# A change to a kernel

A Trainium2 kernel in raw Bass. Each change is traced through the code before it is run; then its result is given, and at the end why.

## The inputs

From the reference program:

~~~python
kernel_name = 'mk_decoder_postln_d1_seqx_r4_7f9eba'
~~~

The reference program's inputs, by name, type and shape:

~~~text
x: float32 [32, 112, 256]
ctx_1024: float32 [32, 375, 256]
mask_BxSxS2_ff0: float32 [32, 112, 375]
L0_attn_norm1_w: float32 [256]
L0_attn_in_proj_w: float32 [1064, 256]
L0_attn_conv_w: float32 [544, 1, 4]
L0_attn_conv_b: float32 [544]
L0_attn_A_param: float32 [8, 16]
L0_attn_dt_bias: float32 [8]
L0_attn_D_skip: float32 [8]
L0_attn_out_proj_w: float32 [256, 512]
L0_attn_out_proj_b: float32 [256]
L0_attn_norm2_w: float32 [256]
L0_attn_fc1_w: float32 [1024, 256]
L0_attn_fc1_b: float32 [1024]
L0_attn_fc2_w: float32 [256, 1024]
L0_attn_fc2_b: float32 [256]
L0_xattn_ln_g: float32 [256]
L0_xattn_ln_b: float32 [256]
L0_xattn_cln_g: float32 [256]
L0_xattn_cln_b: float32 [256]
L0_xattn_Wq: float32 [256, 1024]
L0_xattn_Wkv: float32 [256, 128]
L0_xattn_Wout: float32 [1024, 256]
L0_xattn_W1: float32 [256, 2048]
L0_xattn_W2: float32 [1024, 256]
L0_ffn_w1: float32 [1024, 256]
L0_ffn_b1: float32 [1024]
L0_ffn_w2: float32 [256, 1024]
L0_ffn_b2: float32 [256]
~~~

## The kernel

This version passes the check below. Parts that the changes do not touch are left out, as marked.

~~~python
from contextlib import ExitStack
import numpy as np
import concourse.bass as bass
from concourse import mybir
FP32 = mybir.dt.float32
INT32 = mybir.dt.int32
FP16 = mybir.dt.float16
FP8 = mybir.dt.float8e4
ALU = mybir.AluOpType
ACT = mybir.ActivationFunctionType
B, S, D = 32, 112, 256
J = 375
GB = 4
NG = B // GB
T = GB * S
KD = D // 128
DIN, HM, NS, PH = 512, 8, 16, 64
KI = DIN // 128
NT = 3 + 2 * KI
TAPS = 4
Q = 16
NQ = S // Q
HALF = Q // 2
HID = 4 * D
KH = HID // 128
HA, DH = 16, 64
KA = HA * DH // 128
JT, JP = 3, 125
MAGIC = float(0x5F3759DF)
RMS_EPS, LN_EPS, BC_EPS = 1e-6, 1e-5, 1e-6
# ... lines 31 to 33 left out
    def __init__(self, sem, per, first=0, apart=None):
        self.sem, self.per, self.first, self.apart = sem, per, first, apart
    def value(self, i, k):
        return i * self.per + (k + self.first)
def hold(eng, count, i, k=0, apart=None):
    v = count.value(i, k)
    if isinstance(v, int) and v <= 0:
        return
    eng.wait_ge(count.sem, v)
    if apart is not None:
        eng.sem_inc(apart, 1)
RSQRT = 10
def rsqrt(dve, v, y, t, done, i, k):
    dve.tensor_scalar(y.bitcast(INT32), v.bitcast(INT32), -0.5, MAGIC, ALU.mult, ALU.add).then_inc(done.sem, 1)
    for step in range(3):
        hold(dve, done, i, k + 3 * step + 1)
        dve.tensor_tensor(t, y, y, ALU.mult).then_inc(done.sem, 1)
        hold(dve, done, i, k + 3 * step + 2)
        dve.scalar_tensor_tensor(out=t, in0=t, scalar=-0.5, in1=v, op0=ALU.mult, op1=ALU.mult).then_inc(done.sem, 1)
        hold(dve, done, i, k + 3 * step + 3)
        dve.scalar_tensor_tensor(out=y, in0=t, scalar=1.5, in1=y, op0=ALU.add, op1=ALU.mult).then_inc(done.sem, 1)
    hold(dve, done, i, k + RSQRT)
    return k + RSQRT
LN = 3 * GB + 1 + RSQRT
# ... lines 58 to 72 left out
def mixer(nc, ctx0, apart, X, ident, x_in, i_in, x_dram, w):
    ctx = ExitStack()
    with ctx:
        def sb(name, shape, dt=FP32):
            return ctx.enter_context(nc.sbuf_tensor(name, shape, dt))
        def count(name, per, first=0):
            return Count(ctx0.enter_context(nc.semaphore(name)), per, first, apart)
# ... lines 80 to 95 left out
        th = sb("m_th", [128, 2, T])
# ... lines 97 to 125 left out
        PS = ctx.enter_context(nc.psum_tensor("m_ps", [128, 8, 512], FP32))
# ... lines 127 to 140 left out
        a_th = count("a_th", 2 + 2 * KI)
        a_si = count("a_si", 2 + 2 * KI)
# ... lines 143 to 160 left out
        b_x1 = count("b_x1", 2 * 2)
        b_sq = count("b_sq", GB)
        b_nv = count("b_nv", 1 + RSQRT + GB)
        b_xt = count("b_xt", 1, 1)
        b_hn = count("b_hn", KD)
        b_f1 = count("b_f1", KH)
        b_gl = count("b_gl", KH, 1)
        b_f2 = count("b_f2", GB)
        b_r = count("b_r", 2 * 2)
        b_s = count("b_s", 2, 1)
        b_ln = count("b_ln", LN)
        block = ctx.enter_context(nc.Block())
        def bank(n):
            return PS[:, n, :]
        def blk(ap, l0, l1, step=1):
            return ap.rearrange("p c (k l) -> p c k l", l=Q)[:, :, :, l0:l1:step]
        @block.sync
        def _(sp):
            sp.dma_start(ident[:, :], w["ident"]).then_inc(i_in, 16)
            for dst, src in ((w_in[:, :, :], w["w_in"]), (cols[:, 0:33], w["cols"]), (cw[:, :, :], w["cw"]), (zg[0:S, 0:2, :], w["causal"])):
                sp.dma_start(dst, src).then_inc(s_w1.sem, 16)
            for dst, src in ((w_out[:, :, :], w["w_out"]), (bo[:, :], w["bo"]), (fc1[:, :, :], w["fc1"]), (fc2[:, :, :], w["fc2"]), (bf2[:, :], w["bf2"])):
                sp.dma_start(dst, src).then_inc(s_w2.sem, 16)
            with sp.Fori(1, NG) as i:
                hold(sp, x_in, i)
                sp.dma_start(X[:, bass.ds(i * GB, GB), :], x_dram[bass.ds(i * GB, GB), :, :].rearrange("b s d -> s b d")).then_inc(x_in.sem, 16)
        @block.tensor
        def _(pe):
            def turn_tokens(i):
                hold(pe, a_nv, i, 1 + RSQRT + GB)
                hold(pe, b_s, i - 1)
                for k in range(KD):
                    for b in range(GB):
                        last = pe.transpose(bank(6 + k)[:, b * S:(b + 1) * S], xs[:, b, k * 128:(k + 1) * 128], ident[0:S, 0:S])
                last.then_inc(a_xt.sem, 1)
            def in_tile(n, to):
                for k in range(KD):
                    last = pe.matmul(to, w_in[:, k, n * 128:(n + 1) * 128], xn[:, k, :], start=(k == 0), stop=(k == KD - 1))
                last.then_inc(a_proj.sem, 1)
            def dt_tile(i):
                hold(pe, a_xn, i, KD)
                in_tile(0, bank(6)[:, 0:T])
            def stage_a(i):
                hold(pe, b_mc, i)
                hold(pe, b_yt, i)
                for n in range(1, NT):
                    if n >= 5:
                        done, k = ((a_cv, 3), (a_cv, 6), (a_si, 3), (a_si, 4), (a_si, 5), (a_si, 6))[n - 5]
                        hold(pe, done, i, k)
                    in_tile(n, bank(n % 4)[:, 0:T])
                    if n == 6:
                        hold(pe, a_bsq, i, 2)
                        for c in range(2):
                            for b in range(GB):
                                last = pe.matmul(bank(5)[0:S, c * GB + b:c * GB + b + 1], th[:, c, b * S:(b + 1) * S], head0,
                                                 start=True, stop=True)
                        last.then_inc(a_bst.sem, 1)
                    if n == 9:
                        hold(pe, a_rr, i, 1 + RSQRT)
                        for c in range(2):
                            for b in range(GB):
                                last = pe.matmul(bank(4 + c)[:, b * S:(b + 1) * S], rr[:, c * GB + b:c * GB + b + 1].to_broadcast([S, 128]),
                                                 ident[0:S, 0:S], start=True, stop=True)
                            last.then_inc(a_bb.sem, 1)
            def turn_u(i):
                hold(pe, a_si, i, 2 + 2 * KI)
                for b in range(GB):
                    if b >= 2:
                        hold(pe, a_uTc, i, b - 1)
                    for k in range(KI):
                        last = pe.transpose(bank(b % 2)[0:S, k * 128:(k + 1) * 128], ua[:, k, b * S:(b + 1) * S], ident[:, :])
                    last.then_inc(a_uT.sem, 1)
            def stage_b1(i, more=True):
                hold(pe, a_Lm, i, 2 * HM)
                hold(pe, a_R, i, a_R.per)
                hold(pe, b_gl, i)
                hold(pe, a_uTc, i, GB)
                def scan_out(b):
                    hold(pe, b_mc, i, 2 * b + 2)
                    if b >= 2:
                        hold(pe, b_yt, i, KI * (b - 1))
                    for h in range(HM):
                        last = pe.matmul(bank(4 + b % 2)[PH * (h % 2):PH * (h % 2) + PH, (h // 2) * S:(h // 2 + 1) * S],
                                         uT[:, b, h * PH:(h + 1) * PH], MTs[:, b % 2, :, h, :], start=True, stop=True)
                    last.then_inc(b_y.sem, 1)
                for b in range(GB):
                    for half, blocks in enumerate((range(0, 4), range(4, NQ))):
                        if b >= 2:
                            hold(pe, b_mc, i, 2 * (b - 2) + half + 1)
                        for j in blocks:
                            for c in range(2):
                                last = pe.matmul(bank(2 * (b % 2) + half)[0:S, (j % 4) * 128:(j % 4 + 1) * 128],
                                                 Rb[:, c, b, j * S:(j + 1) * S], Lm[:, c, b * NQ + j, :, :],
                                                 start=(c == 0), stop=(c == 1))
                        last.then_inc(b_mt.sem, 1)
                    if more and b == 3:
                        dt_tile(i + 1)
                    if b >= 1:
                        scan_out(b - 1)
                    if more and b == 2:
                        turn_tokens(i + 1)
                scan_out(GB - 1)
            def out_project(i, more=True):
                hold(pe, b_s, i)
                if more:
                    hold(pe, a_abs, i + 1, 1)
                    hold(pe, a_rl, i + 1, 1)
                for b in range(GB):
                    hold(pe, b_yg, i, b + 1)
                    for k in range(KI):
                        last = pe.matmul(bank(6 + b // 2)[0:S, (b % 2) * D:(b % 2 + 1) * D], yg[:, k, b * S:(b + 1) * S], w_out[:, k, :],
                                         start=(k == 0), stop=(k == KI - 1))
                    last.then_inc(b_op.sem, 1)
            def hidden(i, more=True):
                hold(pe, b_nv, i, 1 + RSQRT + GB)
                for k in range(KD):
                    for b in range(GB):
                        last = pe.transpose(bank(6 + k)[:, b * S:(b + 1) * S], xs[:, b, k * 128:(k + 1) * 128], ident[0:S, 0:S])
                last.then_inc(b_xt.sem, 1)
                hold(pe, b_hn, i, KD)
                for n in range(KH):
                    if n == 2:
                        if more:
                            hold(pe, a_dB, i + 1, 2)
                        else:
                            hold(pe, b_yt, i, b_yt.per)
                    if n >= 4:
                        hold(pe, b_gl, i, n - 3)
                    for k in range(KD):
                        last = pe.matmul(bank(4 + (n + 2) % 4)[:, 0:T], fc1[:, k, n * 128:(n + 1) * 128], xn[:, k, :],
                                         start=(k == 0), stop=(k == KD - 1))
                    last.then_inc(b_f1.sem, 1)
            def down(i):
                hold(pe, b_gl, i, KH)
                for b in range(GB):
                    for k in range(KH):
                        last = pe.matmul(bank(6 + b // 2)[0:S, (b % 2) * D:(b % 2 + 1) * D], gl[:, k, b * S:(b + 1) * S], fc2[:, k, :],
                                         start=(k == 0), stop=(k == KH - 1))
                    last.then_inc(b_f2.sem, 1)
            pe.sem_inc(b_xt.sem, 1)
            pe.wait_ge(i_in, 16)
            pe.wait_ge(s_w1.sem, 64)
            pe.wait_ge(s_w2.sem, 80)
            pe.wait_ge(s_prep.sem, 1)
            pe.wait_ge(s_zero.sem, 5)
            turn_tokens(0)
            dt_tile(0)
            stage_a(0)
            turn_u(0)
            with pe.Fori(0, NG - 1) as g:
                stage_b1(g)
                out_project(g)
                stage_a(g + 1)
                hidden(g)
                turn_u(g + 1)
                down(g)
            stage_b1(NG - 1, more=False)
            out_project(NG - 1, more=False)
            hidden(NG - 1, more=False)
            down(NG - 1)
        @block.scalar
        def _(act):
            def square_sums(i, src, done, dst):
                for b in range(GB):
                    if b >= 2:
                        hold(act, done, i, b - 1)
                    act.activation(th[0:S, b % 2, 0:D], src(b), ACT.Square, accum_out=dst[:, b:b + 1]).then_inc(done.sem, 1)
            def squares_a(i):
                act.wait_ge(x_in.sem, x_in.value(i, 16))
                hold(act, a_nv, i)
                square_sums(i, lambda b: X[:, bass.ds(i * GB + b, 1), :].rearrange("p o d -> p (o d)"), a_sq, st[:, 0:4])
            def normed_a(i):
                hold(act, a_xt, i, 1)
                for k in range(KD):
                    act.activation(xn[:, k, :], bank(6 + k)[:, 0:T], ACT.Copy, scale=n1w[:, k:k + 1]).then_inc(a_xn.sem, 1)
            def squares_b(i):
                hold(act, b_x1, i, 4)
                square_sums(i, lambda b: x1[:, b, :], b_sq, st[:, 4:8])
            def step_parts(i):
                hold(act, a_proj, i, 1)
                hold(act, a_Lm, i)
                act.activation(ew, bank(6)[:, 0:T], ACT.Abs, bias=dtb).then_inc(a_abs.sem, 1)
                hold(act, a_abs, i, 1)
                act.activation(ew, ew, ACT.Exp, scale=-1.0).then_inc(a_abs.sem, 1)
            def tiles_a(i, more=True):
                def tap(c, n, dst):
                    hold(act, a_proj, i, n + 1)
                    act.activation(dst, bank(n % 4)[:, 0:T], ACT.Identity, scale=cw[:, c, TAPS - 1:TAPS], bias=conv_b[:, c:c + 1]).then_inc(a_tap.sem, 1)
                def tanh_half(m, src, ready, k):
                    hold(act, ready, i, k)
                    if m >= 2:
                        hold(act, a_si, i, m - 1)
                    act.activation(th[:, m % 2, :], src, ACT.Tanh, scale=0.5).then_inc(a_th.sem, 1)
                hold(act, a_L, i)
                tap(0, 1, BCa[:, 0, :])
                tap(1, 2, BCa[:, 1, :])
                tanh_half(0, BCa[:, 0, :], a_cv, 3)
                tanh_half(1, BCa[:, 1, :], a_cv, 6)
                for c in range(2):
                    hold(act, a_si, i, c + 1)
                    act.activation(th[:, c, :], BCa[:, c, :], ACT.Square).then_inc(a_bsq.sem, 1)
                hold(act, a_bst, i, 1)
                for m in range(KI):
                    tanh_half(2 + m, bank((3 + m) % 4)[:, 0:T], a_proj, 4 + m)
                hold(act, b_yt, i)
                for m in range(KI + 1):
                    if m == 3 and more:
                        normed_b(i - 1)
                    if m < KI:
                        tap(2 + m, 3 + KI + m, ua[:, m, :])
                    if m >= 1:
                        tanh_half(2 + KI + m - 1, ua[:, m - 1, :], a_cv, 6 + 3 * m)
            def turned_u(i):
                for b in range(GB):
                    hold(act, a_uT, i, b + 1)
                    act.activation(uT[:, b, :], bank(b % 2)[0:S, :], ACT.Copy).then_inc(a_uTc.sem, 1)
            def heads(i):
                hold(act, a_L, i, 2)
                hold(act, b_mt, i)
                for c in range(2):
                    for h in range(HM):
                        act.activation(Lm[:, c, :, h, :], Lp[:, c, :].rearrange("p (k l) -> p k l", l=Q), ACT.Copy,
                                       scale=hmask[:, h:h + 1]).then_inc(a_Lm.sem, 1)
            def normed_b(i):
                hold(act, b_xt, i, 1)
                for k in range(KD):
                    act.activation(xn[:, k, :], bank(6 + k)[:, 0:T], ACT.Copy, scale=n2w[:, k:k + 1]).then_inc(b_hn.sem, 1)
            def hidden(i):
                for n in range(KH):
                    hold(act, b_f1, i, n + 1)
                    act.activation(gl[:, n, :], bank(4 + (n + 2) % 4)[:, 0:T], ACT.Gelu_apprx_tanh, bias=fb1[:, n:n + 1]).then_inc(b_gl.sem, 1)
            act.dma_start(X[:, 0:GB, :], x_dram[0:GB, :, :].rearrange("b s d -> s b d")).then_inc(x_in.sem, 16)
            act.sem_inc(b_gl.sem, 1)
            act.wait_ge(s_acol.sem, 2)
            act.wait_ge(s_zero.sem, 5)
            act.wait_ge(s_w1.sem, 64)
            act.wait_ge(s_w2.sem, 80)
            act.activation(w_out[:, :, :], w_out[:, :, :], ACT.Copy, scale=0.25).then_inc(s_prep.sem, 1)
            squares_a(0)
            normed_a(0)
            step_parts(0)
            tiles_a(0, more=False)
            turned_u(0)
            heads(0)
            with act.Fori(0, NG - 1) as g:
                squares_a(g + 1)
                normed_a(g + 1)
                step_parts(g + 1)
                squares_b(g)
                tiles_a(g + 1)
                hidden(g)
                turned_u(g + 1)
                heads(g + 1)
            squares_b(NG - 1)
            normed_b(NG - 1)
            hidden(NG - 1)
        @block.vector
        def _(dve):
            def scaled_tokens(i, sums, done, src, dst, waits):
                v, y, t = st[:, 8:12], st[:, 12:16], st[:, 16:20]
                waits()
                dve.tensor_scalar(v, sums, 1.0 / D, RMS_EPS, ALU.mult, ALU.add).then_inc(done.sem, 1)
                hold(dve, done, i, 1)
                n = rsqrt(dve, v, y, t, done, i, 1)
                for b in range(GB):
                    dve.tensor_scalar(dst[:, b, :], src(b), y[:, b:b + 1], None, ALU.mult).then_inc(done.sem, 1)
            def tokens_a(i):
                def ready():
                    hold(dve, a_sq, i, GB)
                    hold(dve, b_xt, i - 1)
                scaled_tokens(i, st[:, 0:4], a_nv, lambda b: X[:, bass.ds(i * GB + b, 1), :].rearrange("p o d -> p (o d)"), xs, ready)
            def step_relu(i):
                hold(dve, a_abs, i, 1)
                hold(dve, a_Lm, i)
                dve.tensor_scalar(relu, bank(6)[:, 0:T], dtb, 0.0, ALU.add, ALU.max).then_inc(a_rl.sem, 1)
            def tiles_a(i, more=True):
                def taps(c, n, dst):
                    hold(dve, a_tap, i, c + 1)
                    src = bank(n % 4)[:, 0:T].rearrange("p (b s) -> p b s", s=S)
                    acc = dst.rearrange("p (b s) -> p b s", s=S)
                    for k in range(1, TAPS):
                        if k > 1:
                            hold(dve, a_cv, i, 3 * c + k - 1)
                        dve.scalar_tensor_tensor(out=acc[:, :, k:S], in0=src[:, :, 0:S - k], scalar=cw[:, c, TAPS - 1 - k:TAPS - k],
                                                       in1=acc[:, :, k:S], op0=ALU.mult, op1=ALU.add).then_inc(a_cv.sem, 1)
                def silu(m, src, dst):
                    hold(dve, a_th, i, m + 1)
                    dve.scalar_tensor_tensor(out=dst, in0=th[:, m % 2, :], scalar=1.0, in1=src, op0=ALU.add, op1=ALU.mult).then_inc(a_si.sem, 1)
                taps(0, 1, BCa[:, 0, :])
                taps(1, 2, BCa[:, 1, :])
                silu(0, BCa[:, 0, :], BCa[:, 0, :])
                silu(1, BCa[:, 1, :], BCa[:, 1, :])
                if more:
                    tokens_b(i - 1)
                for m in range(KI):
                    silu(2 + m, bank((3 + m) % 4)[:, 0:T], zg[:, m, :])
                hold(dve, a_bst, i, 1)
                v, y, t = st[:, 20:28], rr[:, :], st[:, 28:36]
                dve.tensor_scalar(v, bank(5)[0:S, 0:8], 4.0 * BC_EPS, None, ALU.add).then_inc(a_rr.sem, 1)
                hold(dve, a_rr, i, 1)
                rsqrt(dve, v, y, t, a_rr, i, 1)
                scale_bc(i)
                for m in range(KI + 1):
                    if m < KI:
                        taps(2 + m, 3 + KI + m, ua[:, m, :])
                    if m >= 1:
                        silu(2 + KI + m - 1, ua[:, m - 1, :], ua[:, m - 1, :])
            def softplus(i):
                hold(dve, a_abs, i, 2)
                hold(dve, a_R, i)
                dve.tensor_scalar(Rs[:, :], ew, LOG1P[10], None, ALU.mult).then_inc(a_dt.sem, 1)
                n = 1
                for c in range(9, -1, -1):
                    hold(dve, a_dt, i, n)
                    dve.scalar_tensor_tensor(out=Rs[:, :], in0=Rs[:, :], scalar=LOG1P[c], in1=ew, op0=ALU.add, op1=ALU.mult).then_inc(a_dt.sem, 1)
                    n += 1
                hold(dve, a_dt, i, n)
                dve.tensor_tensor(D2[:, 1, :], Rs[:, :], relu, ALU.add).then_inc(a_dt.sem, 1)
            def factors(i):
                n = 11
                hold(dve, a_dt, i, n + 1)
                dve.tensor_scalar(D2[:, 0, :], D2[:, 1, :], na_col, None, ALU.mult).then_inc(a_dt.sem, 1)
                hold(dve, a_dt, i, n + 2)
                dve.tensor_tensor(Rs[:, :], D2[:, 0, :], D2[:, 1, :], ALU.mult).then_inc(a_dt.sem, 1)
                hold(dve, a_dt, i, n + 3)
                dve.tensor_scalar(Rs[:, :], Rs[:, :], -1.0, 1.0, ALU.mult, ALU.add).then_inc(a_dt.sem, 1)
                hold(dve, a_dt, i, n + 4)
                dve.reciprocal(Rs[:, :], Rs[:, :]).then_inc(a_dt.sem, 1)
                hold(dve, a_dt, i, n + 5)
                for c in range(2):
                    dve.tensor_tensor(E2[:, c, :], D2[:, c, :], Rs[:, :], ALU.mult).then_inc(a_dt.sem, 1)
            def scale_bc(i):
                hold(dve, a_bb, i, 2)
                hold(dve, a_dt, i, a_dt.per)
                dve.tensor_tensor(BCa[:, 1, :], bank(5)[:, 0:T], BCa[:, 1, :], ALU.mult).then_inc(a_dB.sem, 1)
                dve.tensor_tensor(dB[:, :], bank(4)[:, 0:T], BCa[:, 0, :], ALU.mult).then_inc(a_dB.sem, 1)
                hold(dve, a_dB, i, 2)
                dve.tensor_tensor(dB[:, :], dB[:, :], D2[:, 1, :], ALU.mult).then_inc(a_dB.sem, 1)
            def left(i):
                hold(dve, a_ch, i, a_ch.per)
                hold(dve, a_dB, i, 3)
                hold(dve, a_Lm, i)
                cn = BCa[:, 1:2, :]
                for src, l0, l1 in ((Gb, 0, HALF), (Fb, HALF, Q)):
                    dve.tensor_tensor(blk(Lp[:, :, :], l0, l1)[:, ::-1], blk(src[:, :, :], l0, l1), blk(cn, l0, l1).to_broadcast([128, 2, GB * NQ, HALF]),
                                      ALU.mult).then_inc(a_L.sem, 1)
            def causal_part(i, b):
                for half, (j0, j1) in enumerate(((0, 4), (4, NQ))):
                    hold(dve, b_mt, i, 2 * b + half + 1, apart=apart)
                    hold(dve, b_y, i, b - 1, apart=apart)
                    dve.copy_predicated(MTs[:, b % 2, j0:j1, :, :].rearrange("p j h l -> p (j h l)"), causal[:, j0:j1, :, :].rearrange("p j h l -> p (j h l)"),
                                        bank(2 * (b % 2) + half)[0:S, 0:(j1 - j0) * 128]).then_inc(b_mc.sem, 1)
            def stage_b1(i, more=True):
                def gate(b):
                    hold(dve, b_y, i, b + 1)
                    dst = yg[:, :, b * S:(b + 1) * S]
                    for k in range(KI):
                        dve.scalar_tensor_tensor(out=dst[:, k], in0=ua[:, k, b * S:(b + 1) * S], scalar=dskip[:, k:k + 1],
                                                 in1=bank(4 + b % 2)[:, k * S:(k + 1) * S], op0=ALU.mult, op1=ALU.add).then_inc(b_yt.sem, 1)
                    hold(dve, b_yt, i, KI * (b + 1))
                    dve.tensor_tensor(dst, dst, zg[:, :, b * S:(b + 1) * S], ALU.mult).then_inc(b_yg.sem, 1)
                for b in range(1, GB):
                    causal_part(i, b)
                    gate(b - 1)
                    if more and b == 1:
                        tokens_a(i + 1)
                if more:
                    step_relu(i + 1)
                gate(GB - 1)
            def mixed_b(i):
                for c in range(2):
                    hold(dve, b_op, i, 2 * c + 2)
                    dst = x1[:, 2 * c:2 * c + 2, :]
                    dve.tensor_tensor(dst, bank(6 + c)[0:S, :].rearrange("p (b d) -> p b d", d=D), X[:, bass.ds(i * GB + 2 * c, 2), :], ALU.add).then_inc(b_x1.sem, 1)
                    hold(dve, b_x1, i, 2 * c + 1)
                    dve.tensor_tensor(dst, dst, bo[:, :].unsqueeze(1).to_broadcast([S, 2, D]), ALU.add).then_inc(b_x1.sem, 1)
            def tokens_b(i, more=True):
                def ready():
                    hold(dve, b_sq, i, GB)
                    if more:
                        hold(dve, a_xt, i + 1, 1)
                scaled_tokens(i, st[:, 4:8], b_nv, lambda b: x1[:, b, :], xs, ready)
            def stage_b3(i, more=True):
                def ready(b):
                    if b % 2 == 0:
                        c = b // 2
                        hold(dve, b_f2, i, 2 * c + 2)
                        hold(dve, b_r, i, 4)
                        dst = x1[:, 2 * c:2 * c + 2, :]
                        dve.tensor_tensor(dst, bank(6 + c)[0:S, :].rearrange("p (b d) -> p b d", d=D), dst, ALU.add).then_inc(b_s.sem, 1)
                        hold(dve, b_s, i, c + 1)
                def between():
                    if more:
                        causal_part(i + 1, 0)
                layer_norm(dve, i, lambda b: x1[:, b, :], lambda b: X[:, bass.ds(i * GB + b, 1), :].rearrange("p o d -> p (o d)"),
                           bn, mv, st[:, 36:48], b_ln, ready, between=between)
            dve.sem_inc(b_s.sem, 1)
            dve.memset(MTs[:, :, :, :, :], 0.0).then_inc(s_zero.sem, 1)
            dve.wait_ge(s_w1.sem, 64)
            dve.tensor_copy(causal[:, :, :, :].rearrange("p j h l -> p (j h l)"), zg[0:S, 0:2, :].rearrange("p k t -> p (k t)")).then_inc(s_zero.sem, 1)
            dve.tensor_scalar(a_col, a_par, 0.0, None, ALU.max).then_inc(s_acol.sem, 1)
            dve.wait_ge(s_acol.sem, 1)
            dve.tensor_scalar(na_col, a_col, -1.0, None, ALU.mult).then_inc(s_acol.sem, 1)
            dve.wait_ge(s_acol.sem, 2)
            dve.wait_ge(s_w2.sem, 80)
            dve.wait_ge(s_zero.sem, 5)
            tokens_a(0)
            step_relu(0)
            softplus(0)
            factors(0)
            tiles_a(0, more=False)
            left(0)
            causal_part(0, 0)
            with dve.Fori(0, NG - 1) as g:
                stage_b1(g)
                softplus(g + 1)
                factors(g + 1)
                mixed_b(g)
                tiles_a(g + 1)
                left(g + 1)
                stage_b3(g)
            stage_b1(NG - 1, more=False)
            mixed_b(NG - 1)
            tokens_b(NG - 1, more=False)
            stage_b3(NG - 1, more=False)
        @block.gpsimd
        def _(pool):
            def chain(i):
                F, G = Fb[:, :, :], Gb[:, :, :]
                hold(pool, a_dt, i, a_dt.per)
                hold(pool, a_L, i)
                mid = slice(HALF - 1, HALF + 1)
                r = Rs[:, :].rearrange("p (k l) -> p k l", l=Q)
                fm = blk(F, HALF - 1, HALF + 1)
                pool.tensor_tensor(fm[:, 0], r[:, :, mid], ones[:, 0:56].rearrange("p (k l) -> p k l", l=2), ALU.mult).then_inc(a_ch.sem, 1)
                pool.tensor_tensor(fm[:, 1], blk(E2[:, :, :], HALF - 1, HALF + 1)[:, 1], ones[:, 0:56].rearrange("p (k l) -> p k l", l=2), ALU.mult).then_inc(a_ch.sem, 1)
                n = 2
                def pair(ap):
                    return ap.rearrange("p c (k l) -> p c k l", l=2)
                for k in range(1, HALF):
                    lo, hi = HALF - 1 - k, HALF + k
                    new, old = slice(lo, hi + 1, 2 * k + 1), slice(lo + 1, hi, 2 * k - 1)
                    fo, go = F.rearrange("p c (k l) -> p c k l", l=Q)[:, :, :, old], G.rearrange("p c (k l) -> p c k l", l=Q)[:, :, :, old]
                    fn, gn = F.rearrange("p c (k l) -> p c k l", l=Q)[:, :, :, new], G.rearrange("p c (k l) -> p c k l", l=Q)[:, :, :, new]
                    e2 = E2[:, :, :].rearrange("p c (k l) -> p c k l", l=Q)[:, :, :, new]
                    d2 = D2[:, :, :].rearrange("p c (k l) -> p c k l", l=Q)[:, :, :, old]
                    rk = r[:, :, new].unsqueeze(1).to_broadcast([128, 2, GB * NQ, 2])
                    hold(pool, a_ch, i, n)
                    pool.tensor_tensor(pair(tf[:, :, :]), fo, rk, ALU.mult)
                    pool.tensor_tensor(pair(tf2[:, :, :]), fo[:, ::-1], e2, ALU.mult)
                    pool.tensor_tensor(pair(tg[:, :, :]), go[:, ::-1], d2, ALU.mult).then_inc(a_ch.sem, 2)
                    hold(pool, a_ch, i, n + 2)
                    pool.tensor_tensor(fn, pair(tf[:, :, :]), pair(tf2[:, :, :]), ALU.add)
                    pool.tensor_tensor(gn, go, pair(tg[:, :, :]), ALU.subtract).then_inc(a_ch.sem, 2)
                    n += 4
            def right(i):
                F = Fb[:, :, :].rearrange("p c (b j l) -> p c b j l", b=GB, l=Q)
                G = Gb[:, :, :].rearrange("p c (b j l) -> p c b j l", b=GB, l=Q)
                hold(pool, a_ch, i, a_ch.per)
                f_hi, f_lo = F[:, :, :, 0:NQ - 1, Q - 1], F[:, :, :, 1:NQ, 0]
                na = na_col.unsqueeze(1).to_broadcast([128, GB, NQ - 1])
                one = ones[:, 0:1].unsqueeze(1).to_broadcast([128, GB, NQ - 1])
                pool.tensor_tensor(a_sm[:, 0], f_hi[:, 1], na, ALU.mult)
                pool.tensor_tensor(a_sm[:, 1], f_hi[:, 1], one, ALU.mult)
                pool.tensor_tensor(Ej[:, :, :, :], f_lo, f_hi[:, 0:1].to_broadcast([128, 2, GB, NQ - 1]), ALU.mult).then_inc(a_R.sem, 1)
                hold(pool, a_R, i, 1)
                pool.tensor_tensor(Xj[:, :, :, :], f_lo[:, ::-1], a_sm[:, :, :, :], ALU.mult).then_inc(a_R.sem, 1)
                hold(pool, a_R, i, 2)
                pool.tensor_tensor(Ej[:, :, :, :], Ej[:, :, :, :], Xj[:, :, :, :], ALU.add).then_inc(a_R.sem, 1)
                hold(pool, a_R, i, 3)
                pool.tensor_tensor(Xj[:, 0], Ej[:, 1], na, ALU.mult)
                pool.tensor_tensor(Xj[:, 1], Ej[:, 1], one, ALU.mult).then_inc(a_R.sem, 2)
                hold(pool, a_dB, i, 3)
                hold(pool, b_mt, i)
                d = dB[:, :].rearrange("p (b j l) -> p b j l", b=GB, l=Q)
                for c in range(2):
                    for src, l0 in ((F, 0), (G, HALF)):
                        dst = Rb[:, c, :, :].rearrange("p b (j s) -> p b j s", s=S + Q)[:, :, :, l0:l0 + HALF]
                        pool.tensor_tensor(dst, src[:, c, :, :, l0:l0 + HALF], d[:, :, :, l0:l0 + HALF], ALU.mult).then_inc(a_R.sem, 1)
                n = 9
                hold(pool, a_R, i, n)
                for j in range(1, NQ):
                    m = j * Q
                    old = Rb[:, :, :, (j - 1) * S:(j - 1) * S + m]
                    ec = Ej[:, 0:1, :, j - 1:j].to_broadcast([128, 2, GB, m])
                    xe = Xj[:, :, :, j - 1:j].to_broadcast([128, 2, GB, m])
                    pool.tensor_tensor(r1[:, :, :, 0:m], old, ec, ALU.mult)
                    pool.tensor_tensor(r2[:, :, :, 0:m], old[:, ::-1], xe, ALU.mult).then_inc(a_R.sem, 1)
                    n += 1
                    hold(pool, a_R, i, n)
                    pool.tensor_tensor(Rb[:, :, :, j * S:j * S + m], r1[:, :, :, 0:m], r2[:, :, :, 0:m], ALU.add).then_inc(a_R.sem, 1)
                    n += 1
                    hold(pool, a_R, i, n)
            def residuals_b(i):
                hold(pool, b_nv, i, b_nv.per)
                for c in range(2):
                    dst = x1[:, 2 * c:2 * c + 2, :]
                    pool.tensor_tensor(dst, dst, X[:, bass.ds(i * GB + 2 * c, 2), :], ALU.add).then_inc(b_r.sem, 1)
                    hold(pool, b_r, i, 2 * c + 1)
                    pool.tensor_tensor(dst, dst, bf2[:, :].unsqueeze(1).to_broadcast([S, 2, D]), ALU.add).then_inc(b_r.sem, 1)
            pool.memset(Rb[:, :, :, :], 0.0).then_inc(s_zero.sem, 1)
            pool.memset(ones[:, :], 1.0).then_inc(s_zero.sem, 1)
            gm = Gb[:, :, :].rearrange("p c (k l) -> p c k l", l=Q)[:, :, :, HALF - 1:HALF + 1]
            pool.memset(gm[:, 0], 1.0)
            pool.memset(gm[:, 1], 0.0).then_inc(s_zero.sem, 1)
            pool.wait_ge(s_zero.sem, 5)
            pool.wait_ge(s_acol.sem, 2)
            chain(0)
            right(0)
            with pool.Fori(0, NG - 1) as g:
                chain(g + 1)
                right(g + 1)
                residuals_b(g)
            residuals_b(NG - 1)
def cross_attention(nc, ctx0, apart, X, ident, ctx_dram, mask_dram, w):
    ctx = ExitStack()
    with ctx:
        def sb(name, shape, dt=FP32):
            return ctx.enter_context(nc.sbuf_tensor(name, shape, dt))
        def count(name, per, first=0):
            return Count(ctx0.enter_context(nc.semaphore(name)), per, first, apart)
        wq = sb("x_wq", [128, KD, HA * DH])
        wk = sb("x_wk", [128, KD, 128])
        wv = sb("x_wv", [128, KD, DH])
        w1 = sb("x_w1", [128, KD, 2 * HID])
        wo = sb("x_wo", [128, KA, D])
        w2 = sb("x_w2", [128, KH, D])
        cols = sb("x_cols", [128, 8])
        ln_g, ln_b, cg, cb = (cols[:, 2 * n:2 * n + 2] for n in range(4))
        st = sb("x_st", [128, 64])
        bn = sb("x_bn", [128, GB, 6])
        mv = sb("x_mv", [128, GB, 2])
        xs = sb("x_xs", [S, GB, D])
        xn = sb("x_xn", [128, KD, T])
        qT = sb("x_qT", [128, KA, T])
        th = sb("x_th", [128, 2, T])
        ff = sb("x_ff", [128, KH, T])
        cx = sb("x_cx", [JP, 2, JT, D])
        cT = sb("x_cT", [128, KD, J])
        kT = sb("x_kT", [128, 2, J])
        va = sb("x_va", [JP, 2, JT, DH + 1])
        mk = sb("x_mk", [S, 2, J])
        sm = sb("x_sm", [S, 3, J])
        mx = sb("x_mx", [S, GB * HA])
        pr = sb("x_pr", [S, 3, J])
        pT = sb("x_pT", [JP, 3, JT, S])
        rc = sb("x_rc", [S, 2, 4])
        On = sb("x_On", [S, 2, HA * DH])
        OT = sb("x_OT", [128, KA, S])
        so = sb("x_so", [S, GB, D])
        PS = ctx.enter_context(nc.psum_tensor("x_ps", [128, 8, 512], FP32))
        CLN = 3 * JT + 1 + RSQRT
        U = GB * HA
        l_w = count("x_w", 0)
        s_ones = count("x_ones", 0)
        s_half = count("x_half", 0)
        l_cx = [count(f"x_lcx{p}", 32) for p in range(2)]
        l_mk = [count(f"x_lmk{p}", 32) for p in range(2)]
        x_ln = count("x_ln", LN)
        x_xt = count("x_xt", 1, 1)
        x_xn = count("x_xn", KD)
        x_pr = count("x_pr", KA + 2 * KH, 0)
        x_q = count("x_q", KA)
        x_th = count("x_th", KH)
        x_sg = count("x_sg", KH)
        x_ff = count("x_ff", KH, 1)
        c_ln = count("c_ln", GB * CLN)
        c_tr = count("c_tr", 2 * GB, 3)
        c_cT = count("c_cT", 2 * GB)
        c_k = count("c_k", GB)
        c_kc = count("c_kc", GB)
        c_v = count("c_v", GB, 1)
        c_vc = count("c_vc", GB)
        n_mk = count("n_mk", GB)
        h_s = count("h_s", U, 17)
        h_m = count("h_m", U, 17)
        h_e = count("h_e", U, 3)
        h_t = count("h_t", U, 3)
        h_c = count("h_c", U, 3)
        h_o = count("h_o", U, 17)
        h_r = count("h_r", U // 4)
        h_n = count("h_n", U // 4, 3)
        o_t = count("o_t", 2 * GB, 3)
        o_c = count("o_c", 2 * GB)
        o_w = count("o_w", GB, 1)
        o_s = count("o_s", GB, 1)
        o_ln = count("o_ln", LN, 1)
        block = ctx.enter_context(nc.Block())
        def bank(n):
            return PS[:, n, :]
        def token(ap, i, b):
            return ap[:, bass.ds(i * GB + b, 1), :].rearrange("p o d -> p (o d)")
        OT0, OT1, WOUT, TR0, TR1, KEYS, VALS, CTX_LN = 5, 6, 8, 9, 10, 12, 13, 6
        @block.sync
        def _(sp):
            for dst, src in ((cols[:, :], w["x_cols"]), (wq[:, :, :], w["x_wq"]), (wk[:, :, :], w["x_wk"]), (wv[:, :, :], w["x_wv"]),
                             (w1[:, :, :], w["x_w1"]), (wo[:, :, :], w["x_wo"]), (w2[:, :, :], w["x_w2"])):
                sp.dma_start(dst, src).then_inc(l_w.sem, 16)
            with sp.Fori(0, NG) as i:
                for b in range(GB):
                    p = b % 2
                    hold(sp, c_tr, i, 2 * (b - 1))
                    sp.dma_start(cx[:, p, :, :], ctx_dram[bass.ds(i * GB + b, 1), :, :].rearrange("o (t p) d -> p (o t) d", p=JP)).then_inc(l_cx[p].sem, 16)
                    hold(sp, h_m, i, HA * (b - 1))
                    sp.dma_start(mk[:, p, :], mask_dram[bass.ds(i * GB + b, 1), :, :].rearrange("o s j -> s (o j)")).then_inc(l_mk[p].sem, 16)
        @block.gpsimd
        def _(pool):
            pool.memset(va[:, :, :, DH:DH + 1], 1.0).then_inc(s_ones.sem, 1)
            with pool.Fori(0, NG) as i:
                for b in range(GB):
                    hold(pool, l_mk[b % 2], i, 16 * (b // 2 + 1), apart=apart)
                    pool.tensor_scalar(mk[:, b % 2, :], mk[:, b % 2, :], -1.0, None, ALU.mult).then_inc(n_mk.sem, 1)
        @block.tensor
        def _(pe):
            def context(i, b, piece):
                if piece in (TR0, TR1):
                    k = int(piece == TR1)
                    if k == 0:
# ... lines 779 to 844 left out
            def scores(i, u):
                b, h = divmod(u, HA)
                p0 = DH * (h % 2)
                if u < 3:
                    hold(pe, x_ff, i, KH)
                if h == 0:
                    hold(pe, c_kc, i, b + 1)
                hold(pe, h_m, i, u - 2)
                pe.matmul(bank(u % 3)[0:S, 0:J], qT[p0:p0 + DH, h // 2, b * S:(b + 1) * S], kT[p0:p0 + DH, b % 2, :],
                          start=True, stop=True).then_inc(h_s.sem, 1)
            def turn(i, u):
                hold(pe, h_e, i, u + 1)
                hold(pe, h_c, i, u - 1)
                for t in range(JT):
                    last = pe.transpose(bank(3 + u % 2)[0:JP, t * S:(t + 1) * S], pr[:, u % 3, t * JP:(t + 1) * JP], ident[0:S, 0:S])
                last.then_inc(h_t.sem, 1)
            def times_v(i, u):
                b, h = divmod(u, HA)
                if h == 0:
                    hold(pe, c_vc, i, b + 1)
                hold(pe, h_c, i, u + 1)
                hold(pe, h_n, i, u // 4 - 1)
                for t in range(JT):
                    last = pe.matmul(bank(5 + (u // 4) % 2)[0:S, (u % 4) * (DH + 1):(u % 4 + 1) * (DH + 1)], pT[:, u % 3, t, :], va[:, b % 2, t, :],
                                     start=(t == 0), stop=(t == JT - 1))
                last.then_inc(h_o.sem, 1)
# ... lines 871 to 894 left out
            def context(i, b, piece):
                if piece in (TR0, TR1):
                    k = int(piece == TR1)
                    hold(act, c_tr, i, 2 * b + k + 1)
                    if k == 0:
                        hold(act, c_v, i, b)
                    act.activation(cT[:, k, :], bank(7)[:, 0:J], ACT.Identity, scale=cg[:, k:k + 1], bias=cb[:, k:k + 1]).then_inc(c_cT.sem, 1)
                elif piece == KEYS:
                    hold(act, c_k, i, b + 1)
                    hold(act, h_s, i, HA * (b - 1))
                    act.activation(kT[:, b % 2, :], bank(7)[:, 0:J], ACT.Copy).then_inc(c_kc.sem, 1)
            def result(i, b, piece):
                if piece in (OT0, OT1):
                    half = int(piece == OT1)
                    hold(act, o_t, i, 2 * b + half + 1)
                    hold(act, o_w, i, b)
                    act.activation(OT[:, 4 * half:4 * half + 4, :].rearrange("p k s -> p (k s)"), bank(7)[:, 0:4 * S], ACT.Copy).then_inc(o_c.sem, 1)
# ... lines 912 to 948 left out
        def _(dve):
            def context_norm(i, b):
                p = b % 2
                hold(dve, l_cx[p], i, 16 * (b // 2 + 1))
                layer_norm(dve, i, lambda t: cx[:, p, t, :], lambda t: cx[:, p, t, :], bn[0:JP], mv[0:JP], st[0:JP, 0:12], c_ln, lambda t: None,
                           width=JT, k0=CLN * b)
            def values(i, b):
                hold(dve, c_v, i, b + 1)
                hold(dve, h_o, i, HA * (b - 1))
                dve.tensor_copy(va[:, b % 2, :, 0:DH], bank(7)[0:JP, 0:JT * DH].rearrange("p (t d) -> p t d", d=DH)).then_inc(c_vc.sem, 1)
            def residual(i, b):
                hold(dve, o_w, i, b + 1)
                if b == 0:
                    hold(dve, o_ln, i)
                dve.tensor_tensor(so[:, b, :], bank(7)[0:S, 0:D], token(X, i, b), ALU.add).then_inc(o_s.sem, 1)
            def norm_heads(i, n):
                b, quad = divmod(n, 4)
                o = bank(5 + n % 2)[0:S, 0:4 * (DH + 1)].rearrange("p (h d) -> p h d", d=DH + 1)
                hold(dve, h_o, i, 4 * n + 4)
                dve.reciprocal(rc[:, n % 2, :], o[:, :, DH]).then_inc(h_r.sem, 1)
                hold(dve, h_r, i, n + 1)
                hold(dve, o_t, i, 2 * (b - 1))
                dst = On[:, b % 2, quad * 4 * DH:(quad + 1) * 4 * DH].rearrange("p (h d) -> p h d", d=DH)
                dve.tensor_tensor(dst, o[:, :, 0:DH], rc[:, n % 2, :].unsqueeze(2).to_broadcast([S, 4, DH]), ALU.mult).then_inc(h_n.sem, 1)
# ... lines 973 to 975 left out
            with dve.Fori(0, NG) as i:
# ... lines 977 to 988 left out
                for step in range(U + 4):
                    if step < U:
# ... lines 991 to 996 left out
                        dve.tensor_tensor_reduce(sm[:, u % 3, :], bank(u % 3)[0:S, 0:J], mk[:, b % 2, :], 1.0, 3.0e38, ALU.add, ALU.min,
                                                 mx[:, u:u + 1]).then_inc(h_m.sem, 1)
                    if step >= 7 and step % 4 == 3:
                        norm_heads(i, (step - 7) // 4)
                    b, h = divmod(step, HA)
                    if b < GB:
                        if b >= 1 and h == WOUT:
                            residual(i, b - 1)
                        if b < GB - 1 and h == CTX_LN:
                            context_norm(i, b + 1)
                        if b < GB - 1 and h == VALS:
                            values(i, b + 1)
                residual(i, GB - 1)
                layer_norm(dve, i, lambda b: so[:, b, :], lambda b: token(X, i, b), bn[0:S], mv[0:S], st[0:S, 32:44], o_ln,
                           lambda b: hold(dve, o_s, i, b + 1))
def quantized_ffn(nc, ctx0, apart, X, ident, out_dram, w):
    ctx = ExitStack()
    with ctx:
        def sb(name, shape, dt=FP32):
            return ctx.enter_context(nc.sbuf_tensor(name, shape, dt))
        def count(name, per, first=0):
            return Count(ctx0.enter_context(nc.semaphore(name)), per, first, apart)
# ... lines 1019 to 1032 left out
        PS = ctx.enter_context(nc.psum_tensor("f_ps", [128, 8, 512], FP32))
# ... lines 1034 to 1046 left out
        def bank(n):
            return PS[:, n, :]
        def token(ap, i, b):
            return ap[:, bass.ds(i * GB + b, 1), :].rearrange("p o d -> p (o d)")
        @block.sync
        def _(sp):
            for dst, src in ((w1[:, :, :], w["f_w1"]), (w2[:, :, :], w["f_w2"]), (b1[:, :], w["f_b1"]), (b2[:, :], w["f_b2"])):
                sp.dma_start(dst, src).then_inc(l_w.sem, 16)
            with sp.Fori(0, NG) as i:
                hold(sp, f_ln, i, LN)
                sp.dma_start(out_dram[bass.ds(i * GB, GB), :, :].rearrange("b s d -> s b d"), X[:, bass.ds(i * GB, GB), :]).then_inc(f_out.sem, 16)
            sp.wait_ge(f_out.sem, 16 * NG)
# ... lines 1059 to 1076 left out
            def down(i):
                hold(pe, f_hq, i, KH, apart=apart)
                for b in range(GB):
                    if b % 2 == 0:
                        hold(pe, f_oq, i, b // 2 - 1, apart=apart)
                    for k in range(KH):
                        last = pe.matmul(bank(6 + b // 2)[0:S, (b % 2) * D:(b % 2 + 1) * D], hq[:, k, b * S:(b + 1) * S], w2q[:, k, :],
                                         start=(k == 0), stop=(k == KH - 1))
                    last.then_inc(f_o.sem, 1)
# ... lines 1086 to 1089 left out
        def _(act):
            act.sem_inc(f_xn.sem, f_xn.first)
            act.sem_inc(f_hq.sem, f_hq.first)
            act.wait_ge(l_w.sem, 64)
            with act.Fori(0, NG) as i:
                hold(act, f_xt, i, 1)
                for k in range(KD):
                    act.activation(xn[:, k, :], bank(4 + k)[:, 0:T], ACT.Copy).then_inc(f_xn.sem, 1)
                for n in range(KH):
                    hold(act, f_h, i, n + 1, apart=apart)
                    act.activation(hq[:, n, :], bank(n % 4)[:, 0:T], ACT.Relu, bias=b1[:, n:n + 1], saturate=False).then_inc(f_hq.sem, 1)
# ... lines 1101 to 1119 left out
def program(nc, x, ctx_dram, mask_dram, w, out):
    with ExitStack() as ctx:
        X = ctx.enter_context(nc.sbuf_tensor("X", [S, B, D], FP32))
        ident = ctx.enter_context(nc.sbuf_tensor("ident", [128, 128], FP32))
        x_in = Count(ctx.enter_context(nc.semaphore("x_in")), 16)
        i_in = ctx.enter_context(nc.semaphore("i_in"))
        apart = ctx.enter_context(nc.semaphore("waits_apart"))
        mixer(nc, ctx, apart, X, ident, x_in, i_in, x, w)
        cross_attention(nc, ctx, apart, X, ident, ctx_dram, mask_dram, w)
        quantized_ffn(nc, ctx, apart, X, ident, out, w)
def lay_out(inp):
    f = {k: np.asarray(v) for k, v in inp.items()}
    out = {}
    def ktiles(a):
        return a.reshape(-1, 128, a.shape[1]).transpose(1, 0, 2)
    def cols(a):
        return a.reshape(-1, 128).T
    def rows(a):
        return np.broadcast_to(a[None, :], (S, a.shape[0]))
# ... lines 1139 to 1141 left out
    wi = np.concatenate([np.repeat(wd, NS, 0), np.tile(wb, (HM, 1)), np.tile(wc, (HM, 1)), z, u], 0)
    out["w_in"] = ktiles(wi.T)
    cwt = f["L0_attn_conv_w"][:, 0, :]
    cwt = np.concatenate([np.tile(cwt[DIN:DIN + NS], (HM, 1)), np.tile(cwt[DIN + NS:], (HM, 1)), cwt[:DIN]], 0)
    out["cw"] = ktiles(cwt)
    cb = f["L0_attn_conv_b"]
    cb = np.concatenate([np.tile(cb[DIN:DIN + NS], HM), np.tile(cb[DIN + NS:], HM), cb[:DIN]], 0)
# ... lines 1149 to 1175 left out
def kernel(**inputs):
# ... lines 1177 to 1180 left out
    def given(name, a):
        arrays[f"in_{name}"] = np.ascontiguousarray(a)
        return nc.dram_tensor(f"in_{name}", a.shape, mybir.dt.from_np(a.dtype), kind="ExternalInput").ap()
# ... lines 1184 to 1187 left out
    out = nc.dram_tensor("out", (B, S, D), FP32, kind="ExternalOutput").ap()
# ... lines 1189 to 1191 left out
~~~

## The check

Each version is built for the chip and then run in the instruction-level simulator with its race detector on. The run must end, and the outputs must be finite and agree with the reference within bounds. A version can fail by a data race, a semaphore race, a deadlock, NaN or inf, wrong values, a read of memory that it has not written, or a refusal by the build. The simulator fills memory that was never written with NaN and refuses most reads of bytes that still belong to an earlier tile.

## Change 1, to the kernel above

~~~diff
--- before.py
+++ after.py
@@ -360,11 +360,13 @@
                     hold(act, a_si, i, c + 1)
                     act.activation(th[:, c, :], BCa[:, c, :], ACT.Square).then_inc(a_bsq.sem, 1)
                 hold(act, a_bst, i, 1)
+                if more:
+                    squares_b(i - 1)
                 for m in range(KI):
                     tanh_half(2 + m, bank((3 + m) % 4)[:, 0:T], a_proj, 4 + m)
                 hold(act, b_yt, i)
                 for m in range(KI + 1):
-                    if m == 3 and more:
+                    if m == 1 and more:
                         normed_b(i - 1)
                     if m < KI:
                         tap(2 + m, 3 + KI + m, ua[:, m, :])
@@ -406,7 +408,6 @@
                 squares_a(g + 1)
                 normed_a(g + 1)
                 step_parts(g + 1)
-                squares_b(g)
                 tiles_a(g + 1)
                 hidden(g)
                 turned_u(g + 1)
@@ -451,9 +452,11 @@
                 silu(0, BCa[:, 0, :], BCa[:, 0, :])
                 silu(1, BCa[:, 1, :], BCa[:, 1, :])
                 if more:
-                    tokens_b(i - 1)
+                    mixed_b(i - 1)
                 for m in range(KI):
                     silu(2 + m, bank((3 + m) % 4)[:, 0:T], zg[:, m, :])
+                if more:
+                    tokens_b(i - 1)
                 hold(dve, a_bst, i, 1)
                 v, y, t = st[:, 20:28], rr[:, :], st[:, 28:36]
                 dve.tensor_scalar(v, bank(5)[0:S, 0:8], 4.0 * BC_EPS, None, ALU.add).then_inc(a_rr.sem, 1)
@@ -575,7 +578,6 @@
                 stage_b1(g)
                 softplus(g + 1)
                 factors(g + 1)
-                mixed_b(g)
                 tiles_a(g + 1)
                 left(g + 1)
                 stage_b3(g)
~~~

### Trace

1. Hunks in order.
 - ACT `tiles_a`: `squares_b(i - 1)` goes in after `hold(act, a_bst, i, 1)`. It touches `x1`, `th[0:S, b % 2, 0:D]`, `st[:, 4:8]`, `b_x1` and `b_sq`.
 - ACT `tiles_a`: `normed_b(i - 1)` moves from m = 3 to m = 1. It touches banks 6 and 7, `xn`, `b_xt` and `b_hn`.
 - ACT loop: `squares_b(g)` leaves its place before `tiles_a`.
 - DVE `tiles_a`: `mixed_b(i - 1)` now follows silu 1, and `tokens_b(i - 1)` follows silu 5.
 - DVE loop: `mixed_b(g)` leaves.

2. Does moving `mixed_b` make a cycle? Take g = 0, i = 1. DVE reaches it after silu 0 and 1, which need only ACT taps and tanh 0 and 1, from PE tiles 1 and 2. PE finished `out_project(0)` before `stage_a(1)`, so `hold(dve, b_op, i, 2 * c + 2)` can be met. ACT then waits `hold(act, b_x1, i, 4)` after `a_bst`. PE gives `a_bst` after tile 6, which needs `a_cv` 6 and `a_bsq` 2, both earlier. No cycle arises here.

3. Does `tokens_b` make one? It needs `b_sq` 4, which ACT issues before tanh 2, and `a_xt` of i, given in `stage_b1`. PE tiles 7, 8, 9 and 10 need `a_si` 3 to 6, that is silu 2 to 5, all before `tokens_b`. PE's `hold(pe, a_rr, i, 1 + RSQRT)` needs DVE past `tokens_b`, and `tokens_b` does not wait for tile 9. That closes it.

4. `normed_b` at m = 1: it waits `b_xt`, given by PE `hidden(g)` after all of `stage_a(g+1)`. `stage_a` needs silu 5 and `a_rr`, neither of which needs a tap beyond m = 0; tile 7 for that tap is already issued. `hidden` waits `b_nv` complete, which DVE reaches in `tokens_b`. `xn` is overwritten only after PE's transposes, and the Trainium skill states that matmuls complete in program order, so tiles 1 to 10 have read it. The other DVE taps follow. No deadlock appears for g = 0, a middle g or g = 6, since counts shift by `per` alike.

5. Banks: `mixed_b` reads banks 6 and 7 later than before. `stage_a` writes banks 0 to 3 for projections, then 5 and 4. The next writer of 6 and 7 is `hidden`, after `hold(pe, b_nv, i, 1 + RSQRT + GB)`, which follows `b_sq`, `b_x1` and so both reads. No conflict.

6. `x1`, `st`, `xs`: ACT reads `x1` after `b_x1` 4. `st[:, 4:8]` is read after `b_sq` 4. Scratch `st[:, 8:20]` was last used by `tokens_a(i)`; `a_xt` of i lies behind its `a_nv`. `xs` is freed by the same `a_xt`. Pool `residuals_b` waits `b_nv.per`. All ordered.

7. `th` on entry to `squares_b`: earlier contents are the Squares read by PE's `bst` matmuls, closed by `hold(act, a_bst, i, 1)`. Inside, b = 2 waits `b_sq` 1 and b = 3 waits `b_sq` 2, because they rewrite the slots of b = 0 and 1.

8. `th` on exit: is the write of b = 2 to `th[0:S, 0, 0:256]` ordered with the next write to slot 0? The next ACT instructions are b = 3, then `tanh_half(2, ...)`, writing `th[:, 0, :]`, 448 columns on all 128 partitions. Its waits are `a_proj` 4 (PE tile 3) and `a_si` 1 (silu 0). Both were raised before `squares_b`. Neither follows `b_sq` 3. Likewise tanh 3 rewrites slot 1 after b = 3, with `a_proj` 5 and `a_si` 2, neither behind `b_sq` 4.

9. Could another edge close it? `b_sq` 4 is waited on only by DVE's `tokens_b`, which now sits after silu 5, too late for tanh 2 and 3. Previously taps, `a_tap`, `a_cv` 3 and `tanh_half(0)` stood between, a round trip through DVE. The removed placement took that chain away. Queue FIFO gives issue order; the Trainium skill says back-to-back ACTIVATEs overlap by about 93 ns, so issue does not close it. The `if b >= 2` hold guards just this kind of rewrite.

10. Weighing: no cycle and no wrong operand; values would stay right if writes landed in order. The one fault is the unordered pair of ACT writes to `th`, at g = 0 on every schedule. What remains uncertain is whether the detector counts two in-order writes of one engine. The forecast is a data race on `th`.

Verdict before the run: it fails with a data race (chance of passing: 24 in 100).

### Result

The version failed with a data race.

~~~text
RaceCondition: Single-core race (core 0)
WRITE(m_th) without proper synchronization with prior op WRITE(m_th) which is Activation instruction #65, but this WRITE is only synchronized with Activation instructions through #64.
Prior Instruction I-933 : ACT Activation wait:S[b_sq]>=R[Activation_tmp_930] out=[dt.float32@m_th_set:[[896, 112], [1, 256]], dt.float32@m_st_set+6:[[64, 112], [1, 1]]] in=[dt.float32@m_x1_set+512:[[1024, 112], [1, 256]], 0, 1, 0] func=ActivationFunctionType.Square  update:S[b_sq]++1
Current Instruction I-942 : ACT Activation wait:S[a_si]>=R[Activation_tmp_914] out=[dt.float32@m_th_set:[[896, 128], [1, 448]]] in=[dt.float32@m_ps_set+1536:[[4096, 128], [1, 448]], 0, 0.5, 0] func=ActivationFunctionType.Tanh  update:S[a_th]++1
~~~

## Trying a fix

Step 8 of the trace found this fault. I-933 writes `x1` offset 512 into `st` column 6, so it is `squares_b` at b = 2; I-942 is `tanh_half(2, ...)` on bank 3, whose `a_si` wait orders Activation only through #64, not #65. A wait for all four `b_sq` counts also covers b = 3 against tanh 3.

~~~diff
--- before.py
+++ after.py
@@ -363,4 +363,5 @@
                 if more:
                     squares_b(i - 1)
+                    hold(act, b_sq, i - 1, GB)
                 for m in range(KI):
                     tanh_half(2 + m, bank((3 + m) % 4)[:, 0:T], a_proj, 4 + m)
~~~

The wait counts `GB` increments of block i - 1, all raised by the `squares_b` just issued, so both slots of `th` are settled before tanh 2 and 3. ACT waits only for its own earlier instructions, so no cycle arises, and the wait is absent for block 0, which has no such squares. The remaining risk is a second fault from the moved `mixed_b` or `normed_b` that this race hid; the printed waits appear to cover both. Chance of passing: 90 in 100.

The patched version passed the check.

The run confirms that the added wait closes the race, and no second fault shows; the patched version was not run on a chip. The patch cures the fault. It gives up the overlap of the b = 3 square with tanh 2, which needs only `b_sq` 3. In the cause, "whose `a_si` wait orders Activation only through #64" is false: `a_si` 1 covers ACT only through tanh 0, and #64 comes from the `b_sq` 2 wait before b = 3.

## Why change 1 failed

The checker's rule, shown by the message for this pair, is that a second ACT write to the same bytes needs a wait or an explicit drain that covers the first, even on one engine.

Before the change, `squares_b(g)` stood ahead of `tiles_a(g + 1)`, and the wait on `a_cv` 3 lay before the next write to slot 0.

Harm on a chip is not settled: the Trainium skill gives ACT a strict FIFO queue, and b = 3 lies between the pair.

The trace in hindsight. Step 8 decided it: it named the exact pair on slot 0 and the waits that miss it. Step 9 rightly named the lost chain through `a_tap` and `a_cv` 3.

The result settles step 10's doubt, "whether the detector counts two in-order writes of one engine": it does. Step 8's second pair, on slot 1, is not named by the message and was not tested alone; the wait for all four counts orders it too. The patched version keeps every hunk of the change, and its pass agrees in the simulator with what steps 2 to 6 found on deadlock, banks and `x1`.

To carry over. When a block that writes shared scratch moves within one engine's stream, list the waits that used to lie between its last writes and the next rewrite of each slot. Check that some wait still covers the final trips: inside `square_sums` the `b - 1` holds never cover the last two.
